# A change to a kernel

A Trainium2 kernel in raw Bass. Each change is traced through the code before it is run; then its result is given, and at the end why.

## The inputs

From the reference program:

~~~python
kernel_name = 'mk_vit_tower_cls_d1_tok_img768_r4_6a9a7d'
~~~

The reference program's inputs, by name, type and shape:

~~~text
x: float32 [32, 3, 84, 84]
cls_tok: float32 [1, 1, 192]
L0_tok_W: float32 [192, 3, 16, 16]
L0_tok_b: float32 [192]
L0_attn_W_attn: float32 [192, 576]
L0_attn_b_attn: float32 [576]
L0_attn_W_proj: float32 [192, 192]
L0_attn_b_proj: float32 [192]
L0_ffn_norm1_w: float32 [192]
L0_ffn_w_qkv: float32 [192, 1152]
L0_ffn_w_out: float32 [768, 192]
L0_ffn_norm2_w: float32 [192]
L0_ffn_w_router: float32 [192, 16]
L0_ffn_w_gate_up: float32 [16, 192, 768]
L0_ffn_w_down: float32 [16, 384, 192]
~~~

## The kernel

This version passes the check below. Parts that the changes do not touch are left out, as marked.

~~~python
from contextlib import ExitStack
import numpy as np
import concourse.bass as bass
from concourse import mybir
F32 = mybir.dt.float32
I32 = mybir.dt.int32
U32 = mybir.dt.uint32
ALU = mybir.AluOpType
ACT = mybir.ActivationFunctionType
AX = mybir.AxisListType
IMAGES, CH, SIDE, PATCH = 32, 3, 84, 16
GRID = SIDE // PATCH
S = GRID * GRID + 1
D = 192
# ... lines 15 to 18 left out
GT = 2
GROUPS = TILES // GT
# ... lines 21 to 38 left out
RT = TILES // 2
# ... lines 40 to 58 left out
for _name, _w in (("bcls", D), ("wpatch", PK * D), ("wqkv1", 2 * 3 * D), ("wproj", 2 * D), ("small", 16),
                  ("bprow", D), ("wqk2", 2 * 5 * 2 * C), ("wv2", 2 * D), ("wout", 6 * D), ("wr", 2 * E),
                  ("w2row", D)):
# ... lines 62 to 68 left out
def build_tower(nc, xp, fw, cst, wgu, wdn, moe_in, resid, parts, out):
    ctx = ExitStack()
    with ctx:
# ... lines 72 to 87 left out
        routed = sb("rows_to_route", [128, 2 * GT * 128])
# ... lines 89 to 91 left out
        rs = [sb("rstd_a", [128, 2 * GT]), sb("rstd_b", [128, GT])]
# ... lines 93 to 97 left out
        banks = ctx.enter_context(nc.psum_tensor("banks", [128, 8, 512], F32))
        ps = [banks[:, i, :] for i in range(8)]
# ... lines 100 to 114 left out
        w2row = fview("w2row")
# ... lines 116 to 129 left out
        def of_group(g, s):
# ... lines 131 to 133 left out
            w.hB, w.zB, w.u = hand[g % 2]
# ... lines 135 to 181 left out
        B = [stage_b(g, 1, probs2[:, :], by_key[:, :], attended2[:, :]) for g in range(GROUPS - 1)]
        B += [stage_b(3, 0, None, front[:, _F["wpatch"][0]:_F["small"][0]], xt_flat)]
# ... lines 184 to 222 left out
        ranks = sb("ranks_first_half", [128, RT * E])
# ... lines 224 to 272 left out
        rs_ready = [sem(f"rs_ready_{n}") for n in range(4)]
# ... lines 274 to 281 left out
        sub_ready = [sem("sub_ready_a"), sem("sub_ready_b")]
# ... lines 283 to 290 left out
        u_ready = [sem("u_ready_a"), sem("u_ready_b")]
        ut_done, ut_ready = sem("ut_done"), sem("ut_ready")
        v2_done, v2_ready = sem("v2_done"), sem("v2_ready")
# ... lines 294 to 300 left out
        wo_done, x2_ready = sem("wo_done"), sem("x2_ready")
# ... lines 302 to 306 left out
        ohs_ready, ranks_done, ranks_read = sem("ohs_ready"), sem("ranks_done"), sem("ranks_read")
# ... lines 308 to 374 left out
        def _(sp):
# ... lines 376 to 396 left out
            def tokens_to_dram(g):
                sp.wait_ge(u_ready[1], g * GT + GT)
                for i in range(IPT):
                    sp.dma_start(real_rows[i][:, g * GT:g * GT + GT, :],
                                 B[g].u[32 * i:32 * i + S, :, :]).then_inc(tokens_out[g % 2], 16)
            for g in range(GROUPS):
# ... lines 403 to 407 left out
                if g == 1:
                    load_front("wqk2", "w2row", rest_w_in)
# ... lines 410 to 455 left out
        def _(pool):
# ... lines 457 to 462 left out
            def rstd(g, n):
                s, cols = ((0, GT), (0, 2 * GT), None, (1, GT))[n]
                pool.wait_ge(ve_ready[n], g + 1)
                pool.tensor_tensor(rs[s][:, 0:cols], ve[s][:, 0:cols], const("neghalf")[:, 0:cols], ALU.pow)\
                    .then_inc(rs_ready[n], 1)
# ... lines 468 to 470 left out
            def a2(g):
# ... lines 472 to 475 left out
                pool.tensor_tensor(w.h, w.h, bprow.unsqueeze(1).to_broadcast([128, GT, D]), ALU.add).then_inc(hb_ready, 1)
            def a3(g):
                if g == 1:
                    pool.memset(B[0].p2[:, :, :, :, S:32], 0.0)
                    pool.wait_ge(patch_done, 4)
                    pool.memset(B[0].ot2, 0.0).then_inc(pads_set, 1)
            def a4(g):
                if g == 3:
                    pool.wait_ge(patch_done, TILES)
                    pool.memset(B[3].ot2, 0.0)
# ... lines 486 to 488 left out
            def b1(g):
                w = B[g]
                if B[g].s == 0:
                    pool.wait_ge(z_ready[1], GROUPS)
                    pool.memset(B[g].p2[:, :, :, :, S:32], 0.0).then_inc(pads_set, 1)
            def b2(g):
                w = B[g]
                for n in range(5):
                    if n == 1 and g < 2:
                        a1(g + 2)
                    pool.wait_ge(rope_mul, g * 5 + (n + 1))
                    to = w.kr if n == 0 else w.qr[:, :, :, n - 1, :]
                    pool.tensor_tensor(to, w.tmp[:, n % 2, :, 0], w.tmp[:, n % 2, :, 1], ALU.add).then_inc(rope_add, 1)
            def b6(g):
                w = B[g]
                rstd(g, 3)
                pool.wait_ge(x2_ready, g * 2 + 2)
                pool.tensor_tensor(hsum[:, bass.ds(g * GT, GT), :], w.hB, w.zB, ALU.add).then_inc(hsum_ready, 1)
            def payload_gates(q):
                pool.wait_ge(gates_set, TOPK * (q + 1))
                pool.tensor_tensor(pay_gates[:, q],
                                   oh[:, q].rearrange("p k t e -> p (k t) e").unsqueeze(2).to_broadcast([128, KT, 2, E]),
                                   gate[:, q].rearrange("p k t -> p (k t)").unsqueeze(2).unsqueeze(3)
                                   .to_broadcast([128, KT, 2, E]), ALU.mult).then_inc(pay_gates_set, 1)
            def payload_rows(q):
                pool.wait_ge(ohs_ready, q + 1)
                pool.tensor_tensor(pay_rows[:, q],
                                   oh[:, q].rearrange("p k t e -> p (k t) e").unsqueeze(2).to_broadcast([128, KT, 2, E]),
                                   rows_const[:, q].unsqueeze(3).to_broadcast([128, KT, 2, E]), ALU.mult)\
                    .then_inc(pay_rows_set, 1)
            lead([a1, a2, a3, a4, nothing, nothing, nothing, a8])
            for g in range(2):
                b2(g)
# ... lines 522 to 524 left out
                b6(g)
                a8(g + 2)
            b2(2)
            b1(3)
            b2(3)
# ... lines 530 to 532 left out
            b6(2)
            b6(3)
# ... lines 535 to 577 left out
        def _(act):
# ... lines 579 to 587 left out
            def mask_rows(w):
                act.activation(w.qr_all[C:C + S, 0].rearrange("p i r q -> p (i r) q"),
                               eye[C:C + S, C:C + S].unsqueeze(1).to_broadcast([S, GI * R, S]), ACT.Copy)
                act.activation(w.kbd2_all[C:C + S, 0].rearrange("p i g k -> p (i g) k"),
                               mask1[C:C + S].unsqueeze(1).to_broadcast([S, GI * G, S]), ACT.Copy).then_inc(mask_b, 1)
# ... lines 593 to 620 left out
            def a4(g):
                w = A[g]
                act.wait_ge(sub_ready[0], g + 1)
                act.activation(w.s3, w.s3, ACT.Exp, scale=HD1 ** -0.5).then_inc(exp_ready[0], 1)
                if g == 0:
                    copy_values(A[1], (2, 3))
            def a5(g):
                w = A[g]
                act.wait_ge(pt_done, g * 2 + 1)
                act.activation(w.pT[:, 0:512], w.ps[3][:, :], ACT.Copy).then_inc(pt_ready, 1)
                act.wait_ge(pt_done, g * 2 + 2)
                act.activation(w.pT[:, 512:768], w.ps[0][:, 0:256], ACT.Copy).then_inc(pt_ready, 1)
            def a7(g):
                w = A[g]
                act.wait_ge(ot_done, g + 1)
                for c in range(2):
                    act.activation(w.fTa[:, 256 * c:256 * c + 256], w.ps[2][0:C, 256 * c:256 * c + 256], ACT.Identity,
                                   bias=small[:, 4 + c:5 + c]).then_inc(ot_ready, 1)
            def b1(g):
                w = B[g]
                act.wait_ge(ut_done, g + 1)
# ... lines 642 to 648 stand in the diff
                act.wait_ge(v2_done, g + 1)
                act.activation(w.v2.rearrange("p t n -> p (t n)"), w.ps[1][:, 0:GT * D], ACT.Copy).then_inc(v2_ready, 1)
            def b3(g):
                w = B[g]
                act.wait_ge(sub_ready[1], g + 1)
                act.activation(w.sc[0:104, :], w.sc[0:104, :], ACT.Exp, scale=HD2 ** -0.5).then_inc(exp_ready[1], 1)
                if g < 2:
                    copy_values(A[g + 2], (2, 3))
            def b4(g):
                w = B[g]
                act.wait_ge(pads_set, 1 if B[g].s else 2)
                act.wait_ge(pt2_done, g * 2 + 1)
                act.activation(w.pT2[:, 0:2 * GT * R * S], w.ps[2][:, 0:2 * GT * R * S], ACT.Copy).then_inc(pbd_a, 1)
            def b5(g):
                w = B[g]
                act.wait_ge(pv2_done, g + 1)
                act.activation(w.ot2_by_image[:, 0:2], w.by_image[:, 0:2], ACT.Copy).then_inc(ot2_a, 1)
            def b6(g):
                w = B[g]
                for t in range(GT):
                    act.wait_ge(x2_ready, g * 2 + (t + 1))
                    act.activation(w.u[:, t, :], w.zB[:, t, :], ACT.Square,
                                   accum_out=ms[:, t:t + 1]).then_inc(sq_ready, 1)
            def b7(g):
                w = B[g]
# ... lines 674 to 678 left out
            def copy_ranks():
                act.wait_ge(ranks_done, 1)
                act.activation(ranks[:, :], ps[5][:, RANKS:RANKS + RT * E], ACT.Copy).then_inc(ranks_read, 1)
# ... lines 682 to 690 left out
            def keys(g):
                w = B[g]
                act.wait_ge(rope_add, g * 5 + 1)
                for n in range(G):
                    last = act.activation(w.kbd2[:, :, :, n, :], w.kr, ACT.Identity,
                                          scale=const("group_of_row", C)[:, n:n + 1])
                last.then_inc(kbd2_ready, 1)
            a2(0)
            for phase in (a3, a4, a5, a7):
                phase(0)
                phase(1)
            b1(0)
            for g in range(2):
                b2(g)
                keys(g)
                a2(g + 2)
                a3(g + 2)
                b3(g)
                b4(g)
                a4(g + 2)
                b5(g)
                a5(g + 2)
                b6(g)
                b1(g + 1)
# ... lines 715 to 733 stand in the diff
            gate_exp(1)
            copy_table(0)
            copy_table(1)
            def copy_x(j):
                act.wait_ge(xtr_done, j + 1)
                act.activation(xT.rearrange("p (c n) -> p c n", c=2)[:, :, rows_of(j)],
                               ps[6][:, 0:256].rearrange("p (c n) -> p c n", c=2)[:, :, rows_of(j)],
                               ACT.Copy).then_inc(xT_ready, 1)
            def silu(j):
                for c in range(NF):
                    act.wait_ge(gate_done, j * NF + (c + 1))
                    act.activation(sg[:, 128 * c:128 * c + TILE], gate_banks[c][:, 0:TILE], ACT.Silu).then_inc(sg_ready, 1)
            def silu_wide(j):
                act.wait_ge(gate_done, parts_of(j + 1))
                act.activation(sg, ps[0][:, 0:FF], ACT.Silu).then_inc(sg_ready, 1)
            def copy_h(j):
                act.wait_ge(htr_done, j - E + 1)
                act.activation(hT[j % 2], ps[4][:, 0:FF], ACT.Copy).then_inc(hT_ready, 1)
            copy_x(0)
            for j in range(E):
# ... lines 754 to 779 left out
        def _(dve):
            def layer_stats(g, n, src, ready, meanwhile=nothing):
# ... lines 782 to 789 left out
                last = dve.tensor_scalar(ve[0][:, 0:GT], mom[:, :, 1], LN_EPS, None, ALU.add)
                if n:
                    last = dve.tensor_scalar(ve[0][:, GT:2 * GT], mom[:, :, 1], 1.0 + RMS_EPS, RMS_EPS * LN_EPS,
                                             ALU.mult, ALU.add)
                last.then_inc(ve_ready[n], 1)
                meanwhile(g - 2)
                dve.wait_ge(rs_ready[n], g + 1)
            def normalise(src, to, first, ready):
                for t in range(GT):
                    last = dve.tensor_scalar(to[:, t, :], src[:, t, :], mom[:, t, 0:1], rs[0][:, first + t:first + t + 1],
                                             ALU.subtract, ALU.mult)
# ... lines 801 to 809 left out
            def less_max(g, n, w, rows):
# ... lines 811 to 815 left out
                last.then_inc(sub_ready[n], 1)
            def softmax(g, n, w, rows):
                row_max(g, n, w, rows)
                less_max(g, n, w, rows)
            def row_sums(g, n, w, rows):
                s3 = w.s3
                dve.wait_ge(exp_ready[n], g + 1)
                dve.tensor_reduce(sm[w.s][0:rows, :], s3, AX.X, ALU.add).then_inc(sum_ready[n], 1)
# ... lines 824 to 828 left out
            dve.tensor_tensor(base[:, :], ps[6][:, 0:D], const("pos"), ALU.add).then_inc(base_ready, 1)
            dve.wait_ge(base_ready, 1)
            def embed(g):
# ... lines 832 to 834 left out
                dve.tensor_tensor(w.h, bank[:, 0:GT * D].rearrange("p (t n) -> p t n", t=GT),
                                  base[:, :].unsqueeze(1).to_broadcast([128, GT, D]), ALU.add).then_inc(h_ready, 1)
# ... lines 837 to 844 left out
            def a3(g):
# ... lines 846 to 848 left out
                for c in range(2):
                    dve.wait_ge(k_ready, g * 2 + (c + 1))
                    last = dve.tensor_tensor(
                        w.kbd[:, c], w.k1[:, c].unsqueeze(2).to_broadcast([C, GI, HC, S]),
                        const("head_of_row", C).unsqueeze(1).unsqueeze(3).to_broadcast([C, GI, HC, S]), ALU.mult)
                last.then_inc(kbd_ready, 1)
            def a4(g):
                w = A[g]
                softmax(g, 0, w, 128)
# ... lines 858 to 862 left out
            def a6(g):
                w = A[g]
                dve.wait_ge(o_done, g + 1)
                dve.tensor_tensor(w.o1.rearrange("p t (h d) -> p (t h) d", h=H1),
                                  w.ps[1][:, 0:GT * D].rearrange("p (h d) -> p h d", d=HD1),
                                  rc[w.s][:, :].unsqueeze(2).to_broadcast([128, NR, HD1]), ALU.mult).then_inc(o_ready, 1)
            def a8(g):
                w = A[g]
                if g >= 2:
                    dve.wait_ge(hsum_ready, g - 1)
                dve.wait_ge(hb_ready, g + 1)
                dve.wait_ge(proj_done, g + 1)
                dve.tensor_tensor(w.hB, w.ps[3][:, 0:GT * D].rearrange("p (t n) -> p t n", t=GT), w.h,
                                  ALU.add).then_inc(h1_ready, 1)
                layer_stats(g, 1, w.hB, h1_ready, b8 if g >= 2 else nothing)
                if g >= 2:
                    dve.wait_ge(tokens_out[g % 2], 16 * IPT)
                    dve.wait_ge(mt_done, g - 1)
                normalise(w.hB, w.u, GT, u_ready[0])
                normalise(w.hB, w.zB, 0, z_ready[1])
            def b2(g):
                w = B[g]
# ... lines 885 to 890 stand in the diff
                    eo = w.ps[(2, 3, 0)[n % 3]][0:C, 0:2 * CT].rearrange("p (e i q) -> p e i q", e=2, i=GI)
                    turn = const("turn", C).rearrange("p (m e q) -> p m e q", m=2, e=2)
                    for m in range(2):
                        last = dve.tensor_tensor(w.tmp[:, n % 2, m], eo,
                                                 turn[:, m].unsqueeze(2).to_broadcast([C, 2, GI, S]), ALU.mult)
                    last.then_inc(rope_mul, 1)
            def b3(g):
                softmax(g, 1, B[g], 104)
                row_max(g + 2, 0, A[g + 2], 128)
                weigh(g)
                less_max(g + 2, 0, A[g + 2], 128)
            def weigh(g):
                w = B[g]
                row_sums(g, 1, w, 104)
                dve.wait_ge(pads_set, 1 if B[g].s else 2)
                for t in range(GT):
                    last = dve.tensor_tensor(
                        w.p2[:, t, :, :, 0:S],
                        w.sc[0:104, t * 12 * S:(t + 1) * 12 * S].rearrange("p (i g k) -> p g i k", i=IPT, g=G),
                        rc[w.s][0:104, 12 * t:12 * t + 12].rearrange("p (i g) -> p g i", i=IPT).unsqueeze(3)
                        .to_broadcast([104, G, IPT, S]), ALU.mult)
                last.then_inc(p2_ready, 1)
            def b4(g):
                w = B[g]
                if g == 0:
                    embed(3)
                dve.wait_ge(pt2_done, g * 2 + 2)
                dve.tensor_copy(w.pT2[:, 2 * GT * R * S:], w.ps[3][:, 0:GT * R * S]).then_inc(pbd_d, 1)
            def b5(g):
# ... lines 920 to 938 stand in the diff
                dve.tensor_copy(lg[:, bass.ds(g * (GT * E), GT * E)], w.ps[2][:, 0:GT * E]).then_inc(lg_ready, 1)
            done = [0]
            def then(ins):
                done[0] += 1
                ins.then_inc(r_dve, 1)
                dve.wait_ge(r_dve, done[0])
            def choose(q):
                ts = range(RT * q, RT * q + RT)
                tiles = slice(RT * q, RT * q + RT)
                dve.wait_ge(lg_ready, (q + 1) * RT // GT)
                for t in ts:
                    last = dve.max(top[:, t, :], lg[:, t * E:(t + 1) * E])
                then(last)
                dve.tensor_tensor(gap[:, :], top[:, tiles, 1], top[:, tiles, 0], ALU.subtract).then_inc(gap_ready, 1)
                for t in ts:
                    last = dve.max_index(topi[:, t, :], top[:, t, :], lg[:, t * E:(t + 1) * E])
                then(last)
                then(dve.tensor_scalar(topf[:, :, :], topi[:, tiles, 0:TOPK].rearrange("p t k -> p k t"),
                                       const("unrouted"), None, ALU.add))
                then(dve.tensor_tensor(oh[:, q].rearrange("p k t e -> p (k t) e"),
# ... lines 959 to 963 left out
                dve.tensor_tensor(ohs[:, q, 0:RT], oh[:, q, 0], oh[:, q, 1], ALU.add).then_inc(ohs_ready, 1)
                if q == 0:
                    dve.wait_ge(ohs_ready, 1)
                    dve.tensor_reduce(first_sum[:, :], ohs[:, 0, 0:RT].rearrange("p t e -> p e t"), AX.X, ALU.add)\
                        .then_inc(sum_set, 1)
            def place(q):
                dve.wait_ge(eg_ready, q + 1)
                then(dve.tensor_scalar(den[:, :], eg[:, :], 1.0, None, ALU.add))
                dve.reciprocal(gate[:, q, 0], den[:, :]).then_inc(gates_set, 1)
                dve.wait_ge(gates_set, TOPK * q + 1)
                dve.tensor_tensor(gate[:, q, 1], eg[:, :], gate[:, q, 0], ALU.mult).then_inc(gates_set, 1)
                if q == 0:
                    dve.wait_ge(ranks_read, 1)
                else:
                    dve.wait_ge(ranks_done, 2)
                rank = ranks[:, :] if q == 0 else ps[5][:, RANKS:RANKS + RT * E]
                then(dve.tensor_tensor(pick[:, :, :], oh[:, q].rearrange("p k t e -> p k (t e)"),
                                       rank.unsqueeze(1).to_broadcast([128, TOPK, RT * E]), ALU.mult))
                then(dve.tensor_reduce(slot[:, q], pick[:, :, :].rearrange("p k (t e) -> p (k t) e", e=E), AX.X, ALU.add))
                for k in range(TOPK):
                    dve.tensor_tensor(spot[:, q, k, :, 0:TILE], ramp[:, 0:TILE].unsqueeze(1).to_broadcast([128, RT, TILE]),
                                      slot[:, q, k * RT:k * RT + RT].unsqueeze(2).to_broadcast([128, RT, TILE]),
                                      ALU.is_equal).then_inc(spot_ready, 1)
            lead([a1, nothing, a3, a4, a5, a6, nothing, a8])
            for g in range(2):
                b2(g)
                a3(g + 2)
                b3(g)
                b4(g)
                b5(g)
                a5(g + 2)
                b6(g)
                a8(g + 2)
# ... lines 997 to 1012 stand in the diff
            choose(1)
            place(1)
            dve.tensor_copy(cnt[:, :], ps[5][:, RANKS + RT * E:]).then_inc(cnt_ready, 1)
            fixed = slice(0, TILE)
            dve.wait_ge(fold_done, 1)
            dve.tensor_scalar(ent_rows[fixed, 0, 0:E], ps[3][fixed, 0:E], float(TOKENS), None, ALU.add).then_inc(rows_in, 1)
            then(dve.scalar_tensor_tensor(apart[fixed, 0:E], ps[3][fixed, 0:E], 0.0, const("apart")[fixed, 0:E],
                                          ALU.is_ge, ALU.mult))
            dve.scalar_tensor_tensor(ent_rows[fixed, 1, 0:E], ps[3][fixed, E:2 * E], float(TOPK * TOKENS),
                                     apart[fixed, 0:E], ALU.add, ALU.add).then_inc(rows_in, 1)
            dve.wait_ge(fold_done, 2)
            dve.tensor_copy(ent_gates[fixed, 0:E], ps[4][fixed, 0:E]).then_inc(gates_in, 1)
            dve.wait_ge(cnt_ready, 1)
            then(dve.tensor_tensor(over_step, cnt[:, :].unsqueeze(2).to_broadcast([128, E, LEVELS]),
                                   const("levels").unsqueeze(1).to_broadcast([128, E, LEVELS]), ALU.is_gt))
            then(dve.tensor_reduce(etl[:, :], over_step, AX.X, ALU.add))
            then(dve.tensor_tensor(lessed, etl[:, :].unsqueeze(1).to_broadcast([128, E, E]),
                                   const("less").rearrange("p (a b) -> p a b", a=E), ALU.mult))
            then(dve.tensor_reduce(est[:, :], lessed, AX.X, ALU.add))
            dve.tensor_scalar(first_at[:, :], est[:, :], float(QUARTER), float(128 - TILE), ALU.mult, ALU.add)
            then(dve.tensor_tensor(een[:, :], est[:, :], etl[:, :], ALU.add))
            flat_slot = slot[:, :, :].rearrange("p q a -> p (q a)")
            def over_lists():
                then(dve.tensor_scalar(parts_used[:, :], ramp[0:1, 0:LISTED], float(SHARED), een[0:1, E - 1:E],
                                       ALU.mult, ALU.is_lt))
                then(dve.tensor_reduce(ef[:, 2 * NL:], parts_used[:, :], AX.X, ALU.add))
                dve.tensor_scalar(ef[:, 2 * NL:], ef[:, 2 * NL:], float(E), None, ALU.add)
# ... lines 1040 to 1042 left out
                then(dve.tensor_reduce(e0, le, AX.X, ALU.add))
                then(dve.tensor_scalar(e0, e0, float(E - 1), None, ALU.min))
                then(dve.tensor_scalar(e1, e0, -1.0, float(E - 1), ALU.mult, ALU.add))
                dve.tensor_copy(ei[:, :], ef[:, :]).then_inc(eid_ready, 1)
            def over_tiles():
                then(dve.tensor_tensor(chosen, oh[:, :, :, :, :].rearrange("p q k t e -> p (q k t) e"),
                                       first_at[:, :].unsqueeze(1).to_broadcast([128, 2 * KT, E]), ALU.mult))
                then(dve.tensor_reduce(over_start, chosen, AX.X, ALU.add))
                then(dve.tensor_tensor(over_start, over_start, flat_slot, ALU.add))
                then(dve.tensor_tensor(over_rank, over_start.unsqueeze(2).to_broadcast([128, 2 * KT, LISTED]),
                                       const("tiles").unsqueeze(1).to_broadcast([128, 2 * KT, LISTED]), ALU.is_ge))
                then(dve.tensor_reduce(over_level, over_rank, AX.X, ALU.add))
            def over_payload():
                dve.scalar_tensor_tensor(over_slot, over_level, -128.0, over_start, ALU.mult, ALU.add)
                then(dve.scalar_tensor_tensor(over_number, flat_slot, float(TILE), over_level, ALU.is_ge, ALU.mult))
                then(dve.tensor_tensor(chosen, ramp[:, 1:E + 1].unsqueeze(1).to_broadcast([128, 2 * KT, E]),
                                       over_number.unsqueeze(2).to_broadcast([128, 2 * KT, E]), ALU.is_equal))
                dve.tensor_tensor(pay_over[:, :, 0], chosen, rows_const[:, :, :, 1].rearrange("p q a -> p (q a)").unsqueeze(2).to_broadcast([128, 2 * KT, E]),
                                  ALU.mult).then_inc(over_pay, 1)
                dve.tensor_tensor(pay_over[:, :, 1], chosen,
                                  gate[:, :, :, :].rearrange("p q k t -> p (q k t)").unsqueeze(2)
                                  .to_broadcast([128, 2 * KT, E]), ALU.mult).then_inc(over_pay, 1)
# ... lines 1065 to 1069 left out
            def over_entries():
                dve.wait_ge(over_read, 1)
                dve.tensor_copy(ent_gates[:, E:], over_list[:, E:E + LISTED])
                dve.scalar_tensor_tensor(apart[:, E:], over_list[:, 0:LISTED], 0.0, const("apart")[:, E:],
                                         ALU.is_ge, ALU.mult)
                then(dve.tensor_scalar(over_dest[:, 0:LISTED], over_list[:, 0:LISTED], float(TOPK * TOKENS), None, ALU.add))
                dve.tensor_tensor(ent_rows[:, 1, E:], over_dest[:, 0:LISTED], apart[:, E:], ALU.add).then_inc(over_in, 1)
                then(dve.tensor_scalar(over_row[:, 0:LISTED], over_dest[:, 0:LISTED], float(TOKENS), -float(TOKENS),
                                       ALU.is_ge, ALU.mult))
                dve.tensor_tensor(ent_rows[:, 0, E:], over_dest[:, 0:LISTED], over_row[:, 0:LISTED],
                                  ALU.add).then_inc(over_in, 1)
            def gated(j):
                if j >= 2:
                    dve.wait_ge(y_done, j - 1)
                for c in range(NF):
                    dve.wait_ge(up_done, j * NF + (c + 1))
                    dve.wait_ge(sg_ready, j * NF + (c + 1))
                    dve.tensor_tensor(hT[j % 2][:, 128 * c:128 * c + TILE], up_banks[c][:, 0:TILE],
                                      sg[:, 128 * c:128 * c + TILE], ALU.mult).then_inc(hT_ready, 1)
            def gated_wide(j):
                dve.wait_ge(up_done, parts_of(j + 1))
                dve.wait_ge(sg_ready, parts_of(j + 1))
                dve.tensor_tensor(hh, ps[2][:, 0:FF], sg, ALU.mult).then_inc(hh_ready, 1)
            def scaled_y(j):
                dve.wait_ge(y_done, j + 1)
                rows = rows_of(j)
                dve.tensor_scalar(xy[rows, j * D:j * D + D], ps[5][rows, 0:D], ent_gates[rows, j:j + 1], None,
                                  ALU.mult).then_inc(y_ready, 1)
# ... lines 1098 to 1123 left out
            for n in range(PIECES):
                cols = piece(n)
                dve.wait_ge(piece_in[n], 32)
                dve.tensor_tensor(halves[1][:, cols], halves[1][:, cols], flat_h[:, cols], ALU.add).then_inc(piece_sum, 1)
                dve.wait_ge(piece_sum, n + 1)
                dve.tensor_tensor(halves[0][:, cols], halves[0][:, cols], halves[1][:, cols], ALU.add).then_inc(piece_ready, 1)
        @block.tensor
        def _(pe):
# ... lines 1132 to 1142 left out
            def keep_busy(bank, count):
                for _ in range(count):
                    mm(bank[:, 0:96], eye, eye[:, 0:96], start=True, stop=True)
# ... lines 1146 to 1242 left out
            def b1(g):
                w = B[g]
                if g == 0:
                    keep_busy(w.ps[0], 4)
                elif g < 3:
                    pe.wait_ge(x2_ready, g * 2)
                pe.wait_ge(u_ready[0], g + 1)
                turned(w.ps[0], w.u).then_inc(ut_done, 1)
            def b2(g):
                w = B[g]
                pe.wait_ge(rest_w_in, 16)
                pe.wait_ge(ut_ready, g * 2 + 2)
                for t in range(GT):
                    for k in range(2):
                        last = mm(w.ps[1][:, D * t:D * t + D], w.fTb[:, 256 * k + 128 * t:256 * k + 128 * t + 128],
                                  wv2[:, k, :], start=(k == 0), stop=(k == 1))
                last.then_inc(v2_done, 1)
                if g in (1, 2):
                    pe.wait_ge(lg_ready, g)
                for n in range(5):
                    if n >= 3:
# ... lines 1264 to 1271 stand in the diff
                                      real(w.fTb, k), start=(k == 0), stop=(k == 1))
                    last.then_inc(eo_done, 1)
            def b3(g):
                w = B[g]
                pe.wait_ge(rope_add, g * 5 + 5)
# ... lines 1277 to 1284 stand in the diff
                            last = mm(w.ps[t][0:104, G * S * i:G * S * (i + 1)],
                                      w.qr_all[0:(C + S, C)[e], e, IPT * t + i].rearrange("p r q -> p (r q)"),
                                      w.kbd2_all[0:(C + S, C)[e], e, IPT * t + i].rearrange("p g k -> p (g k)"),
                                      start=(e == 0), stop=(e == 1))
                    last.then_inc(s_done[1], 1)
            def b4(g):
                w = B[g]
                if g == 0:
# ... lines 1293 to 1299 stand in the diff
                        a = (n % 2) * GT * 104 + 104 * t
                        last = pe.transpose(w.ps[(2, 2, 3)[n]][:, a:a + 104], w.p2[:, t, n].rearrange("p i k -> p (i k)"),
                                            eye[0:104, 0:104])
                    if n:
                        last.then_inc(pt2_done, 1)
            def b5(g):
                w = B[g]
                pe.wait_ge(pbd_a, g + 1)
                pe.wait_ge(pbd_d, g + 1)
                probs = w.pT2.rearrange("p (n t r q) -> p n t r q", n=G, t=GT, r=R)
                attended = w.by_image.rearrange("p i (k t) q -> p i t k q", t=GT)
                for t in range(GT):
                    for n in range(2):
                        for i in range(IPT):
                            rows = slice(32 * i, 32 * i + 32)
                            mm(attended[64 * n:64 * n + 64, i, t, 0:R], w.v2[rows, t, 64 * n:64 * n + 64],
                               probs[rows, n, t], start=True, stop=True, tile_position=(32 * i, 64 * n))
                for t in range(GT):
                    for odd in range(2):
                        for i in range(IPT):
                            rows = slice(32 * i, 32 * i + 32)
                            last = mm(attended[64 * odd:64 * odd + 64, i, t, R:R + 2], w.v2[rows, t, 128:192],
                                      probs[rows, 2, t].rearrange("p (r o) q -> p r o q", o=2)[:, :, odd],
                                      start=True, stop=True, tile_position=(32 * i, 64 * odd))
                last.then_inc(pv2_done, 1)
            def b6(g, tiles=range(GT)):
                w = B[g]
                pe.wait_ge(ot2_a, g + 1)
                pe.wait_ge(ot2_d, g + 1)
                for t in tiles:
                    for k in range(6):
                        last = mm(w.ps[(3, 0)[t]][:, 0:D], w.ot2[:, k, t, :],
                                  wout[:, k, :], start=(k == 0), stop=(k == 5))
                    last.then_inc(wo_done, 1)
            def b7(g):
                w = B[g]
                keep_busy(w.ps[1], (0, 0, 0, 8)[g])
                turned(w.ps[1], w.u, lambda t: (u_ready[1], g * GT + t + 1)).then_inc(mt_done, 1)
            def b8(g):
                w = B[g]
                pe.wait_ge(mt_ready, g + 1)
                for t in range(GT):
                    for k in range(2):
                        last = mm(w.ps[2][:, E * t:E * t + E], w.fTr[:, 256 * k + 128 * t:256 * k + 128 * t + 128],
                                  wr[:, k, :], start=(k == 0), stop=(k == 1))
                last.then_inc(lg_done, 1)
            pe.wait_ge(fill_set, 1)
            for _ in range(13):
                mm(ps[7][:, 0:96], zeros[:, 0:128], zeros[:, 0:96], start=True, stop=True)
            def ranks(q):
                pe.wait_ge(ohs_ready, q + 1)
                if q == 0:
                    pe.wait_ge(v2_ready, 3)
                pe.wait_ge(sum_set, 1)
                mm(ps[5][:, RANKS:], const("before"), ohs[:, q].rearrange("p t e -> p (t e)"), start=True, stop=False)
                for t in range(RT):
                    last = mm(ps[5][:, RANKS + (t + 1) * E:], const("ones"),
                              ohs[:, q, t].unsqueeze(1).to_broadcast([128, RT - t, E]),
                              start=False, stop=(q == 0 and t == RT - 1))
                if q:
                    last = mm(ps[5][:, RANKS:], const("ones"),
                              first_sum[:, :].unsqueeze(1).to_broadcast([128, RT + 1, E]), start=False, stop=True)
                last.then_inc(ranks_done, 1)
            def table(n, q):
                pay, pay_set = ((pay_rows, pay_rows_set), (pay_gates, pay_gates_set))[n]
                pe.wait_ge(pay_set, q + 1)
                for k in range(TOPK):
                    pe.wait_ge(spot_ready, q * TOPK + k + 1)
                    for t in range(RT):
                        last = mm(ps[n][32 * t:32 * t + 32, 0:TILE],
                                  pay[:, q, k * RT + t].rearrange("p v e -> p (v e)"), spot[:, q, k, t, 0:TILE],
                                  start=(q == 0 and k == 0), stop=(q == 1 and k == TOPK - 1), tile_position=(0, 32 * t))
                if q:
                    last.then_inc(table_done, 1)
            def fold(n):
                pe.wait_ge(table_ready, n + 1)
# ... lines 1376 to 1402 left out
            a5(1)
            a7(0)
            a6(1)
            a8(0)
            a7(1)
            a8(1)
            b1(0)
            for g in range(2):
                b2(g)
                a3(g + 2)
                b3(g)
                a4(g + 2)
                b4(g)
                b5(g)
                a5(g + 2)
                b6(g)
                a6(g + 2)
                b1(g + 1)
                a7(g + 2)
                b7(g)
# ... lines 1423 to 1439 stand in the diff
            b8(2)
            b7(3)
            keep_busy(ps[7], 3)
            b8(3)
            table(0, 0)
            keep_busy(ps[7], 5)
            ranks(1)
            keep_busy(ps[7], 6)
            table(0, 1)
            table(1, 0)
            fold(0)
            table(1, 1)
            fold(1)
            def x_turn(j):
                pe.wait_ge(gathered[j % GATHERS], j // GATHERS * 16 + 16)
                n = TILE if j < E else 128
                pe.transpose(ps[6][:, 0:n], xy[0:n, j * D:j * D + 128], eye[0:n, 0:n])
                pe.transpose(ps[6][:, 128:128 + n], xy[0:n, j * D + 64:j * D + D], eye[0:n, 0:n]).then_inc(xtr_done, 1)
            def gate_and_up(j):
                banks = (gate_banks, up_banks)
# ... lines 1460 to 1531 left out
            keep_busy(ps[7], 10)
# ... lines 1533 to 1592 left out
def kernel(x, cls_tok, L0_tok_W, L0_tok_b, L0_attn_W_attn, L0_attn_b_attn, L0_attn_W_proj, L0_attn_b_proj,
# ... lines 1594 to 1621 left out
    put("w2row", np.broadcast_to(f(L0_ffn_norm2_w)[None], (128, D)))
# ... lines 1623 to 1645 left out
~~~

## The check

Each version is built for the chip and then run in the instruction-level simulator with its race detector on. The run must end, and the outputs must be finite and agree with the reference within bounds. A version can fail by a data race, a semaphore race, a deadlock, NaN or inf, wrong values, a read of memory that it has not written, or a refusal by the build. The simulator fills memory that was never written with NaN and refuses most reads of bytes that still belong to an earlier tile.

## Change 1, to the kernel above

~~~diff
--- before.py
+++ after.py
@@ -642,7 +642,7 @@
                 for c in range(2):
                     act.activation(w.fTb[:, 256 * c:256 * c + 256], w.ps[0][0:C, 256 * c:256 * c + 256], ACT.Identity,
                                    scale=small[:, 6 + c:7 + c]).then_inc(ut_ready, 1)
-                if g in (0, 3):
+                if g == 0:
                     mask_rows(w)
             def b2(g):
                 w = B[g]
@@ -715,19 +715,20 @@
                 a7(g + 2)
                 b7(g)
             b2(2)
+            keys(2)
             b1(3)
-            keys(2)
+            b2(3)
+            mask_rows(B[3])
             gate_exp(0)
-            b2(3)
-            copy_ranks()
             keys(3)
             b3(2)
             b4(2)
+            copy_ranks()
+            b5(2)
             b3(3)
-            b5(2)
+            b6(2)
             b4(3)
             b5(3)
-            b6(2)
             b6(3)
             b7(2)
             b7(3)
@@ -885,6 +886,10 @@
                 for n in range(5):
                     if n == 1 and g < 2:
                         a1(g + 2)
+                    if n == 1 and g == 3:
+                        softmax(2, 1, B[2], 104)
+                    if n == 2 and g == 3:
+                        weigh(2)
                     dve.wait_ge(eo_done, g * 5 + (n + 1))
                     if n >= 2:
                         dve.wait_ge(rope_add, g * 5 + (n - 1))
@@ -920,19 +925,26 @@
                 w = B[g]
                 dve.wait_ge(pv2_done, g + 1)
                 dve.tensor_copy(w.ot2_by_image[:, 2:4], w.by_image[:, 2:4]).then_inc(ot2_d, 1)
-            def b6(g):
-                w = B[g]
-                for t in range(GT):
-                    dve.wait_ge(wo_done, g * GT + (t + 1))
-                    dve.tensor_tensor(w.zB[:, t, :], w.ps[(3, 0)[t]][:, 0:D], w.zB[:, t, :], ALU.add).then_inc(x2_ready, 1)
+            def attended_sum(g, t):
+                w = B[g]
+                dve.wait_ge(wo_done, g * GT + (t + 1))
+                dve.tensor_tensor(w.zB[:, t, :], w.ps[(3, 0)[t]][:, 0:D], w.zB[:, t, :], ALU.add).then_inc(x2_ready, 1)
+            def mean_square(g):
                 dve.wait_ge(sq_ready, g * GT + GT)
                 dve.tensor_scalar(ve[1][:, :], ms[:, :], 1.0 / D, RMS_EPS, ALU.mult, ALU.add).then_inc(ve_ready[3], 1)
+            def rows_to_route(g):
+                w = B[g]
+                dve.wait_ge(rs_ready[3], g + 1)
+                for t in range(GT):
+                    dve.scalar_tensor_tensor(w.u[:, t, :], w.zB[:, t, :], rs[1][:, t:t + 1], w2row,
+                                             ALU.mult, ALU.mult).then_inc(u_ready[1], 1)
+            def b6(g):
+                for t in range(GT):
+                    attended_sum(g, t)
+                mean_square(g)
                 if g < 2:
                     a6(g + 2)
-                dve.wait_ge(rs_ready[3], g + 1)
-                for t in range(GT):
-                    dve.scalar_tensor_tensor(w.u[:, t, :], w.zB[:, t, :], rs[1][:, t:t + 1], w2row,
-                                             ALU.mult, ALU.mult).then_inc(u_ready[1], 1)
+                rows_to_route(g)
             def b8(g):
                 w = B[g]
                 dve.wait_ge(lg_done, g + 1)
@@ -997,16 +1009,17 @@
             b2(2)
             choose(0)
             b2(3)
-            softmax(2, 1, B[2], 104)
-            weigh(2)
+            b4(2)
+            b5(2)
+            place(0)
             softmax(3, 1, B[3], 104)
-            b4(2)
+            attended_sum(2, 0)
             weigh(3)
-            b5(2)
+            attended_sum(2, 1)
+            mean_square(2)
             b4(3)
-            place(0)
             b5(3)
-            b6(2)
+            rows_to_route(2)
             b6(3)
             b8(2)
             b8(3)
@@ -1264,8 +1277,10 @@
                         pe.wait_ge(rope_mul, g * 5 + (n - 2))
                     if g < 2 and n == 4:
                         a2(g + 2)
-                    if g == 3 and n == 4:
-                        ranks(0)
+                    if g == 2 and n == 4:
+                        b1(3)
+                    if g == 3 and n == 1:
+                        b3(2)
                     for e in range(2):
                         for k in range(2):
                             last = mm(w.ps[(2, 3, 0)[n % 3]][0:C, CT * e:CT * e + CT], wqk2[:, k, (n + 4) % 5, e, :],
@@ -1277,8 +1292,6 @@
                 pe.wait_ge(kbd2_ready, g + 1)
                 pe.wait_ge(mask_b, 1 if g < 3 else 2)
                 pe.wait_ge(v2_ready, g + 1)
-                if g == 2:
-                    pe.wait_ge(ranks_read, 1)
                 for t in range(GT):
                     for i in range(IPT):
                         for e in range(2):
@@ -1293,7 +1306,7 @@
                     for t in range(GT):
                         patch(3, t)
                 else:
-                    keep_busy(w.ps[3], (0, 8, 4, 0)[g])
+                    keep_busy(w.ps[3], (0, 8, 0, 0)[g])
                 pe.wait_ge(p2_ready, g + 1)
                 for n in range(G):
                     for t in range(GT):
@@ -1423,17 +1436,14 @@
                 a8(g + 2)
                 b8(g)
             b2(2)
-            b1(3)
             b2(3)
-            b3(2)
+            b4(2)
+            ranks(0)
+            b5(2)
             b3(3)
-            b4(2)
-            keep_busy(B[2].ps[0], 8)
-            b5(2)
+            b6(2)
             b4(3)
-            b6(2, range(1))
             b5(3)
-            b6(2, range(1, GT))
             b6(3)
             b7(2)
             keep_busy(ps[7], 3)
~~~

### Trace

1. Hunks in order.
   - ACT `b1`: `mask_rows` runs only for g=0.
   - ACT tail: `keys(2)` goes before `b1(3)`, `mask_rows(B[3])` follows `b2(3)`, `copy_ranks()` now stands after `b4(2)`, and `b6(2)` stands before `b4(3)`.
   - DVE `b2`: for g=3, `softmax(2,...)` at n=1 and `weigh(2)` at n=2.
   - DVE `b6` is split into `attended_sum`, `mean_square` and `rows_to_route` (zB, ms, ve[1], rs[1], u).
   - DVE tail: the pieces are interleaved with groups 2 and 3.
   - PE `b2`: `b1(3)` inside g=2 at n=4, `b3(2)` inside g=3 at n=1, `ranks(0)` removed from there.
   - PE `b3`: the wait on `ranks_read` is removed for g=2.
   - PE `b4`: filler matmuls for g=2 go from 4 to 0.
   - PE tail: `b4(2)`, `ranks(0)`, `b5(2)`, `b3(3)`, `b6(2)`, `b4(3)`, `b5(3)`, `b6(3)`.

2. `mask_rows(B[3])`: is the second `mask_b` increment still in time? ACT issues it after `b1(3)` and `b2(3)`. PE `b3(3)` waits `mask_b` 2 and `b3(2)` waits only 1. `b3(2)` therefore does not depend on the moved call. The destination was written after `ut_done` 4 before, and it still is.

3. Can the `b2` nesting deadlock?
   - PE in `b2(2)` at n=4 has waited `rope_mul` 12, then runs `b1(3)`, which needs `u_ready[0]` 4 from the earlier DVE `a8(3)`.
   - ACT runs `b2(2)` (`v2_done` 3), then `keys(2)` (`rope_add` 11), then `b1(3)` (`ut_done` 4). All are available.
   - PE `b2(3)` needs `ut_ready` 8 from ACT `b1(3)`. It issues n=0, giving `eo_done` 16, then `b3(2)`, which needs `rope_add` 15, `kbd2_ready` 3 and `v2_ready` 3. None of these needs group 3.
   - DVE does n=0 (`rope_mul` 16), then softmax(2), whose scores come from `b3(2)`. PE issues that before its n=1. No cycle appears.

4. DVE `weigh(2)` at n=2 waits `exp_ready[1]` 3. ACT reaches `b3(2)` after `b2(3)` (`v2_done` 4), `gate_exp(0)` (fed by choose(0)) and `keys(3)` (`rope_add` 16). Pool supplies 16 after `rope_mul` 16, which DVE gave at n=0. PE at n=4 needs `rope_mul` 17, given by DVE n=1 before `weigh(2)`. This closes.

5. DVE tail against PE and ACT.
   - `b4(2)` waits `pt2_done` 6, and PE `b4(2)` waits `p2_ready` 3, already issued.
   - `place(0)` waits `ranks_read` 1. ACT reaches `copy_ranks` after `b4(2)`, and PE `ranks(0)` needs only `ohs_ready` 1, `v2_ready` 3 and `sum_set` 1.
   - softmax(3) follows PE `b3(3)`, before PE `b6(2)`. `attended_sum(2,0)` needs `wo_done` 5 and `attended_sum(2,1)` needs 6, both from PE `b6(2)`.
   - ACT `b3(3)` comes before its `b6(2)`, so `weigh(3)` gets `exp_ready[1]` 4 first. `mean_square(2)` waits `sq_ready` 6.
   - PE `b4(3)` gets `p2_ready` 4, and ACT `b4(3)` gets `pt2_done` 7.
   No cycle is found in the printed waits. Lines 530 to 532 of Pool are left out.

6. Does the `b6` split let ms, ve[1] or rs[1] be overwritten early? ACT `b6(3)` writes ms after `x2_ready` 7, which DVE issues after `mean_square(2)`. Pool writes rs[1] for g=3 after `ve_ready[3]` reaches 4, given by `mean_square(3)`, after `rows_to_route(2)`. That one waits `rs_ready[3]` 3. For g below 2 the order is the old one. No fault here.

7. The banks of group 2. PE `b2` writes `w.ps[1][:, 0:GT * D]`, columns 0:384. `ranks(0)` writes `ps[5][:, RANKS:]` and waits `v2_ready` 3, the ACT read of B[2].ps[1]. The removed wait on `ranks_read` stood immediately before `b3(2)` wrote `w.ps[0]` and `w.ps[1]`. These lines fit B[2].ps[1] being ps[5]. `b1` on PE also skips its `x2_ready` wait for g=3 only, which fits B[3] using other banks than groups 0 to 2.

8. `ranks(0)` against the scores in ps[5]: can PE write that bank while DVE reads scores? `ranks(0)` follows PE `b4(2)`, which waited `p2_ready` 3. DVE issued that after softmax(2), so the score reads are done. This side is ordered, and the removed wait is no longer needed at `b3(2)`, since `ranks(0)` now comes later.

9. What follows `ranks(0)`? PE runs `b5(2)`:
   `pe.wait_ge(pbd_a, g + 1)`, `pe.wait_ge(pbd_d, g + 1)`, then matmuls into `attended[..., i, t, ...]` from row tiles 32*i.
   With S=26, `attended` has 6 head slots × 2 tiles × 26 = 312 columns per image if R=4. Four images give 1248 columns, more than two banks. The Trainium skill's PSUM page says different row tiles must not access one bank at the same time, so the four row tiles need a bank each. The definition of `by_image` is left out, but four images over B[2]'s four banks put image 1 in w.ps[1], that is ps[5]. The ACT/DVE split into images 0:2 and 2:4 fits this too.

10. Is ACT's read of ps[5] in `copy_ranks` ordered before those matmuls? ACT issues `b4(2)`, whose copy raises `pbd_a` to 3, and then
   `act.wait_ge(ranks_done, 1)`
   `act.activation(ranks[:, :], ps[5][:, RANKS:RANKS + RT * E], ACT.Copy).then_inc(ranks_read, 1)`.
   PE needs `pbd_a` 3, raised before `copy_ranks`, and `pbd_d` 3, raised by DVE `b4(2)`, which stands before `place(0)` and its wait on `ranks_read`. Neither implies that the copy has been made. The last `ranks(0)` matmul raises `ranks_done` to 1, releasing ACT, while PE goes straight to `b5(2)`. The only PE wait on `ranks_read` is the one deleted in `b3`.

11. Do disjoint columns save it? The copy reads from RANKS onward, and the attended columns end near 312. The same PSUM page says the collision rule is per bank × 32-partition quadrant, with disjoint columns colliding as well. The copy covers all 128 partitions, and `attended[64 * n:64 * n + 64]` for n=0,1 covers them too. The overlap stands: PE write and ACT read in ps[5], unordered. The data kept in the rank columns is untouched, so the fault is the bank conflict rather than wrong sums.

12. Remaining places. The dropped filler in PE `b4(2)` only removes writes to w.ps[3]. PE `b3(2)` over w.ps[0] follows `rope_add` 15, which implies that DVE read eo n=2 there. PE `b6(2)` into w.ps[3] and w.ps[0] follows `ot2_a` and `ot2_d` 3, the two reads of the attended banks.

13. Weighing. The semaphore chains appear to complete, so a hang is not expected. The one open access is `b5(2)` writing bank 5 beside `copy_ranks()`, after the removal of `pe.wait_ge(ranks_read, 1)`. It rests on `by_image` covering w.ps[1], which the shapes and row tiles support strongly. The forecast is a reported PSUM bank race.

Verdict before the run: it fails with a data race (chance of passing: 14 in 100).

### Result

The version failed with a data race.

~~~text
PsumBankConflict: PSUM bank conflict (core 0): PE WRITE(banks) and the earlier Activation READ(banks) both use PSUM bank 5, partitions 0-31, and nothing orders them: the earlier instruction is Activation instruction #154 and engine PE is only synchronized with Activation instructions through #153.
Prior Instruction I-2236 : ACT Activation wait:S[ranks_done]>=1 out=[dt.float32@ranks_first_half_set:[[64, 128], [1, 64]]] in=[dt.float32@banks_set+2992:[[4096, 128], [1, 64]], 0, 1, 0] func=ActivationFunctionType.Copy  update:S[ranks_read]++1
Current Instruction I-4241 :  PE Matmult out=[dt.float32@banks_set+2560:[[4096, 64], [52, 4], [1, 26]]] in=[dt.float32@probs2_by_key_set+79872:[[2496, 32], [1, 104]], dt.float32@experts_set+1003232:[[30720, 32], [1, 64]]] start_tensor_calc=True stop_tensor_calc=True tile_size=(32, 64) tile_position=(32, 0) 
~~~

## Trying a fix

Steps 9 and 10 found it. The bank 5 read is Activation #154, I-2236, which waits `ranks_done` and raises `ranks_read`; I-4241 is a 32-row matmul of `b5(2)`, synchronized only through #153. PE must wait for `ranks_read` 1 between `ranks(0)` and `b5(2)`.

~~~diff
--- before.py
+++ after.py
@@ -1440,4 +1440,5 @@
             b4(2)
             ranks(0)
+            pe.wait_ge(ranks_read, 1)
             b5(2)
             b3(3)
~~~

`ranks_read` reaches 1 only when the ACT copy has completed, so every later PE write to bank 5 is ordered behind it. The new wait should not close a cycle: ACT reaches `copy_ranks()` after `b4(2)`, whose `pt2_done` 5 PE has already issued, and the copy needs only `ranks(0)`. The remaining risk is a second conflict in the reordered tail, or in left-out lines, that this one hid. Chance of passing: 85 in 100.

The patched version passed the check.

The run confirms that the added wait orders the reported pair and that no deadlock or second fault shows in the simulator; the patched version was not run on a chip. It cures the fault and gives up the overlap of `copy_ranks()` with `b5(2)`, matmuls into other banks included. "PE must wait for `ranks_read` 1" is too strong: `copy_ranks()` moved before ACT `b4(2)` would, by the printed waits, be covered by `pbd_a` 3.

## Why change 1 failed

The rule that decides the case, from the Trainium skill's PSUM page, goes by bank and 32-partition quadrant, so disjoint columns give no protection. Before the change, `pe.wait_ge(ranks_read, 1)` stood before the writes of PE `b3(2)`, and `b5(2)` came later in PE's queue. A chip is exposed too: the page measures an error and wrong read data when such accesses overlap in time, even at disjoint columns.

The trace in hindsight. The forecast was right, by the real cause, and step 10 decided it. One step has a false detail. Step 7 says PE `b1` skips its `x2_ready` wait for g=3 only, but the g=0 branch has no such wait either; for g=0 it would ask for 0, so nothing else in the trace changes. Steps 7 and 9 inferred B[2]'s `w.ps[1]` as `ps[5]` without the left-out definitions. The message settles what the verdict needs of this: offset 2560 with `tile_position=(32, 0)` is image 1 in bank 5, and its step of 52 (2 tiles × 26) and its runs of 26 fit the 312 columns per image. Step 4's claim that `gate_exp(0)` is fed by `choose(0)` rests on left-out lines. Step 11 is right that the stored ranks stay intact, though on a chip the colliding read itself can return wrong values. The trace named no second fault, and the patched version showed none.

To carry over. When a wait is deleted, or a PSUM read moves past the increment that another engine's next writer of that bank waits for, check that some remaining wait still covers the read, by bank and quadrant even where the columns are disjoint.
